# Rounding of the phase turns moved from the Pool engine to the Vector engine, with a double-buffered `whole` and its place in the preamble and step schedule

A Trainium2 kernel in raw Bass, reviewed for correctness before it was run.

## The reference

~~~python
import numpy as np
import jax
import jax.numpy as jnp
def _softmax(x, axis=-1):
    return jax.nn.softmax(x, axis=axis)
def _gelu(x):
    return jax.nn.gelu(x, approximate=True)
def _silu(x):
    return jax.nn.silu(x)
def _sigmoid(x):
    return jax.nn.sigmoid(x)
def _layernorm(x, axis=-1, eps=1e-05):
    m = jnp.mean(x, axis=axis, keepdims=True)
    v = jnp.var(x, axis=axis, keepdims=True)
    return (x - m) / jnp.sqrt(v + eps)
def _scatter_add(tgt, idx, src, axis=0):
    return tgt.at[idx].add(src)
def _segment_sum(src, seg, n):
    return jax.ops.segment_sum(src, seg, n)
kernel_name = 'mk_adaln_ffn_d1_seqx_r4_da1406'
def setup_inputs(seed: int=0):
    np.random.seed(seed)
    _w = jnp.asarray
    def _rec_inputs():
        import jax
        import jax.numpy as jnp
        _rk = jax.random.key(seed)
        x = -0.0003929 + 0.9999 * jax.random.normal(jax.random.fold_in(_rk, 1), (128, 64, 1024), jnp.float32)
        _lenS = 64 - jax.random.randint(jax.random.fold_in(_rk, 7), (128,), 0, max(1, 64 // 4) + 1, jnp.int32)
        _lenS2 = 64 - jax.random.randint(jax.random.fold_in(_rk, 8), (128,), 0, max(1, 64 // 4) + 1, jnp.int32)
        itok_B_8_3872 = jax.random.randint(jax.random.fold_in(_rk, 11), (128,), 8, 3873, jnp.int32)
        return (x, itok_B_8_3872)
    x, itok_B_8_3872 = _rec_inputs()
    def _L0_cond_setup():
        import math
        import jax, jax.numpy as jnp
        import numpy as np
        H, N, B, L = (64, 64, 16, 1024)
        DT_MIN, DT_MAX = (0.001, 0.1)
        def _get_kernel(log_dt, C, log_A_real, A_imag, length):
            Cc = C[..., 0] + 1j * C[..., 1]
            dt = jnp.exp(log_dt)
            A = -jnp.exp(log_A_real) + 1j * A_imag
            dtA = A * dt[:, None]
            P = dtA[:, :, None] * jnp.arange(length, dtype=jnp.float32)
            Cs = Cc * (jnp.exp(dtA) - 1.0) / A
            K = 2.0 * jnp.einsum('hn,hnl->hl', Cs, jnp.exp(P)).real
            return K
        key = jax.random.key(seed)
        ks = jax.random.split(key, 6)
        u = jax.random.normal(ks[0], (B, H, L), dtype=jnp.float32)
        length = jax.random.randint(ks[1], (B,), 0, L)
        log_dt = jax.random.uniform(ks[2], (H,), dtype=jnp.float32) * (math.log(DT_MAX) - math.log(DT_MIN)) + math.log(DT_MIN)
        C = jax.random.normal(ks[3], (H, N, 2), dtype=jnp.float32)
        log_A_real = jnp.log(0.5 * jnp.ones((H, N), dtype=jnp.float32))
        A_imag = math.pi * jnp.broadcast_to(jnp.arange(N, dtype=jnp.float32), (H, N))
        D = jax.random.normal(ks[4], (H,), dtype=jnp.float32)
        return {'u': u, 'length': length, 'log_dt': log_dt, 'C': C, 'log_A_real': log_A_real, 'A_imag': A_imag, 'D': D}
    _L0_cond_all = _L0_cond_setup()
    _L0_cond_in = {k: v for k, v in _L0_cond_all.items() if k in ('log_dt', 'C', 'log_A_real', 'A_imag', 'D')}
    del _L0_cond_all
    def _L0_ffn_setup():
        import jax, jax.numpy as jnp
        import numpy as np
        R = 16
        LORA_ALPHA = 16
        SCALING = LORA_ALPHA / R
        key = jax.random.key(seed)
        kx, kr, ka = jax.random.split(key, 3)
        B, S, D, DO, E = (4, 512, 1024, 1024, 8)
        x = jax.random.normal(kx, (B, S, D), dtype=jnp.float32)
        bound_r = 1.0 / np.sqrt(D)
        route_w = jax.random.uniform(kr, (E, D), jnp.float32, -bound_r, bound_r)
        bound_a = 1.0 / np.sqrt(D)
        A = jax.random.uniform(ka, (E, R, D), jnp.float32, -bound_a, bound_a)
        kb = jax.random.fold_in(key, 7)
        Bw = jax.random.normal(kb, (E, DO, R), dtype=jnp.float32) * 0.02
        return {'x': x, 'route_w': route_w, 'A': A, 'Bw': Bw}
    _L0_ffn_all = _L0_ffn_setup()
    _L0_ffn_in = {k: v for k, v in _L0_ffn_all.items() if k in ('route_w', 'A', 'Bw')}
    del _L0_ffn_all
    return {'x': x, 'itok_B_8_3872': itok_B_8_3872, 'L0_cond_log_dt': _L0_cond_in['log_dt'], 'L0_cond_C': _L0_cond_in['C'], 'L0_cond_log_A_real': _L0_cond_in['log_A_real'], 'L0_cond_A_imag': _L0_cond_in['A_imag'], 'L0_cond_D': _L0_cond_in['D'], 'L0_ffn_route_w': _L0_ffn_in['route_w'], 'L0_ffn_A': _L0_ffn_in['A'], 'L0_ffn_Bw': _L0_ffn_in['Bw']}
def reference(x, itok_B_8_3872, L0_cond_log_dt, L0_cond_C, L0_cond_log_A_real, L0_cond_A_imag, L0_cond_D, L0_ffn_route_w, L0_ffn_A, L0_ffn_Bw):
    import jax
    import jax.numpy as jnp
    def _L0_cond_ref(u, length, log_dt, C, log_A_real, A_imag, D):
        import math
        import jax, jax.numpy as jnp
        import numpy as np
        H, N, B, L = (64, 64, 16, 1024)
        DT_MIN, DT_MAX = (0.001, 0.1)
        def _get_kernel(log_dt, C, log_A_real, A_imag, length):
            Cc = C[..., 0] + 1j * C[..., 1]
            dt = jnp.exp(log_dt)
            A = -jnp.exp(log_A_real) + 1j * A_imag
            dtA = A * dt[:, None]
            P = dtA[:, :, None] * jnp.arange(length, dtype=jnp.float32)
            Cs = Cc * (jnp.exp(dtA) - 1.0) / A
            K = 2.0 * jnp.einsum('hn,hnl->hl', Cs, jnp.exp(P)).real
            return K
        Bq, Hq, Lq = u.shape
        mask = (jnp.arange(Lq) < length[:, None]).astype(u.dtype)
        u_m = u * mask[:, None, :]
        kernel = _get_kernel(log_dt, C, log_A_real, A_imag, Lq)
        n = 2 * Lq
        k_f = jnp.fft.rfft(kernel, n=n)
        u_f = jnp.fft.rfft(u_m, n=n)
        y = jnp.fft.irfft(u_f * k_f, n=n)[..., :Lq]
        y = y + u_m * D[:, None]
        return y * mask[:, None, :]
    def _L0_ffn_ref(x, route_w, A, Bw):
        import jax, jax.numpy as jnp
        import numpy as np
        R = 16
        LORA_ALPHA = 16
        SCALING = LORA_ALPHA / R
        logits = jnp.einsum('bsd,ed->bse', x, route_w)
        topk_v, topk_idx = jax.lax.top_k(logits, 1)
        E = logits.shape[-1]
        route_weight = jax.nn.one_hot(topk_idx[..., 0], E, dtype=logits.dtype) * topk_v
        h = jnp.einsum('bsd,erd->bser', x, A)
        wh = route_weight[..., None] * h
        out = jnp.einsum('bser,eor->bso', wh, Bw) * SCALING
        return out
    x = x + _L0_ffn_ref(_L0_cond_ref(x, itok_B_8_3872, L0_cond_log_dt, L0_cond_C, L0_cond_log_A_real, L0_cond_A_imag, L0_cond_D), L0_ffn_route_w, L0_ffn_A, L0_ffn_Bw)
    return x
_drawn_inputs = setup_inputs
def setup_inputs(seed=0):
    import zlib
    import numpy as np
    out = dict(_drawn_inputs(seed))
    spreads = {'L0_cond_log_A_real': (-0.6931471824645996, 0.2)}
    factors = {}
    for name, (base, spread) in spreads.items():
        noise = np.random.default_rng([zlib.crc32(name.encode()), seed]).standard_normal(out[name].shape)
        drawn = base * np.exp(spread * noise) if base else spread * noise
        out[name] = jnp.asarray(drawn.astype(out[name].dtype))
    for name, factor in factors.items():
        out[name] = (out[name] * factor).astype(out[name].dtype)
    return out
~~~

## The kernel before

This version passed the check below.

Parts that the change does not touch are left out, as marked.

~~~python
import concourse.bass as bass
import numpy as np
from concourse import mybir
from contextlib import ExitStack
F32 = mybir.dt.float32
F32R = mybir.dt.float32r
I32 = mybir.dt.int32
ALU = mybir.AluOpType
ACT = mybir.ActivationFunctionType
AX = mybir.AxisListType
P = 128
ROUND = 12582912.0
TURN = 6.283185
def conv_ffn_kernel(nc, x, lens, log_dt, Cw, log_A_real, A_imag, D, route_w, Aw, Bw, out):
    B, H, L = x.shape
    N = A_imag.shape[1]
    E, R, _ = Aw.shape
    ER = E * R
    NB = L // P
    NE = NB // 2
    Q = 2 * P
    NS = NE - 1
    NW = ER + E
    HALF = L // 2
# ... lines 25 to 27 left out
    with ctx:
        def sb(name, shape, dt=F32):
            return ctx.enter_context(nc.sbuf_tensor(name, shape, dt))
        def bank(name):
            return ctx.enter_context(nc.psum_tensor(name, [P, 512], F32))
        def sem(name):
            return ctx.enter_context(nc.semaphore(name))
        ident = sb("ident", [P, P])
        swap = sb("swap", [P, P])
        egrid = sb("egrid", [P, Q])
        grid16 = sb("grid16", [P, G16])
        desc = sb("desc", [P, E])
        quarter = sb("quarter", [P, 1])
        posn = sb("posn", [P, NB])
        lens_i = sb("lens_i", [P, P], I32)
        lens_f = sb("lens_f", [P, P])
        mask = sb("mask", [P, 2, NE, P])
        zeros = sb("zeros", [1, P])
        Dcol = sb("Dcol", [P, H])
        route_nat = sb("route_nat", [E, L])
        A_nat = sb("A_nat", [P, L])
        B_nat = sb("B_nat", [P, NB, ER])
        Wt = sb("Wt", [P, NB, NW])
        Bw_hi = sb("Bw_hi", [P, L], F32R)
        Bw_lo = sb("Bw_lo", [P, L], F32R)
        logs = sb("logs", [H, N + 1])
        A_im = sb("A_im", [H, N])
        C_nat = sb("C_nat", [H, N, 2])
        V, VH, VL, RHO = range(4)
        LR, BM, AM, BR, CK = range(5)
        pack1 = sb("pack1", [H, 4, 2, N])
        pack2 = sb("pack2", [H, 5, 2, N])
        tab1 = sb("tab1", [P, 4, H])
        tab2 = sb("tab2", [P, 5, H])
        FIRST_HEADS = 8
        MAG_PARTS = [slice(0, FIRST_HEADS), slice(FIRST_HEADS, H)]
        rho16 = sb("rho16", [P, H, G16])
        magP = sb("magP", [P, H, G16])
        magQ = sb("magQ", [P, H, G16])
        ex = sb("ex", [H, 5, 2 * N])
        exps = sb("exps", [H, N + 1])
        w = sb("w", [H, N])
        w12 = sb("w12", [H, N], F32R)
        w2 = sb("w2", [H, N])
        v12 = sb("v12", [H, N], F32R)
        tmp = sb("tmp", [H, 2, N])
        err = sb("err", [H, N])
        ptmp = sb("ptmp", [H, N])
        pair = sb("pair", [H, 2, 2, N])
        prod = sb("prod", [H, 2, 2, N])
        CL = sb("CL", [H, 2, N])
        QQ = sb("QQ", [H, 2, N])
        phase = sb("phase", [H, 2, N])
        rr = sb("rr", [H, 2 * N])
        er = sb("er", [H, 2 * N])
        sine = sb("sine", [H, 2, N])
        sine_half = sb("sine_half", [H, 2, N])
        cm1 = sb("cm1", [H, 2, N])
        xt = [sb(f"xt{s}", [P, L]) for s in range(4)]
        Xhi = [sb(f"Xhi{s}", [P, 2, HALF], F32R) for s in range(2)]
        Xlo = [sb(f"Xlo{s}", [P, 2, HALF], F32R) for s in range(2)]
        turns_h = [sb(f"turns_h{s}", [P, Q]) for s in range(2)]
        turns_t = [sb(f"turns_t{s}", [P, Q]) for s in range(2)]
        whole = sb("whole", [P, Q])
        frac1 = [sb(f"frac1_{s}", [P, Q]) for s in range(2)]
        frac2 = sb("frac2", [P, Q])
        fraction = [sb(f"fraction{s}", [P, Q]) for s in range(2)]
        wave = [sb(f"wave_{s}", [P, Q]) for s in range(2)]
        wave1 = sb("wave1", [P, Q])
        Grev = [sb(f"Grev{s}", [P, Q]) for s in range(2)]
        Ghi = [sb(f"Ghi{s}", [P, Q], F32R) for s in range(4)]
        Glo = [sb(f"Glo{s}", [P, Q], F32R) for s in range(4)]
        m1 = [sb(f"m1_{s}", [P, 2, P]) for s in range(2)]
        Mx = [sb(f"Mx{s}", [P, P + 1]) for s in range(2)]
        kcol = [sb(f"kcol{s}", [P, 2]) for s in range(2)]
        Bhi = [sb(f"Bhi{s}", [P, 2, P], F32R) for s in range(2)]
        Blo = [sb(f"Blo{s}", [P, 2, P], F32R) for s in range(2)]
        Traw = [sb(f"Traw{s}", [P, Q]) for s in range(2)]
        Thi = [sb(f"Thi{s}", [P, 2, P], F32R) for s in range(2)]
        Tlo = [sb(f"Tlo{s}", [P, 2, P], F32R) for s in range(2)]
        Sf = [sb(f"Sf{s}", [P, NS * P]) for s in range(2)]
        brought = sb("brought", [P, P])
        Shi = [sb(f"Shi{s}", [P, NS * P], F32R) for s in range(2)]
        Slo = [sb(f"Slo{s}", [P, NS * P], F32R) for s in range(2)]
        Y = sb("Y", [P, 2, NE, P])
        top = sb("top", [P, 1])
        rank = sb("rank", [P, E])
        best = sb("best", [P, 1])
        gate = sb("gate", [P, E])
        wh = sb("wh", [P, ER])
        whi = [sb(f"whi{s}", [P, P], F32R) for s in range(2)]
        wlo = [sb(f"wlo{s}", [P, P], F32R) for s in range(2)]
        ost = [sb(f"ost{s}", [P, L]) for s in range(2)]
        kdram = nc.dram_tensor("kdram", [2, P + Q], F32, kind="Internal").ap()
        psX = [bank("psXe"), bank("psXo")]
        psY = [bank("psYe"), bank("psYo")]
        psS = bank("psS")
        psZ = bank("psZ")
        psO = [bank("psO0"), bank("psO1")]
        psB = psO[0][:, :].rearrange("p (j w) -> p j w", j=2)[:, :, 0:P + 1]
        psWh = psZ[:, 256:256 + P]
        in_logs = sem("in_logs")
        in_par = sem("in_par")
        in_len = sem("in_len")
        in_D = sem("in_D")
        in_rw = sem("in_rw")
        in_A = sem("in_A")
        in_B = sem("in_B")
        pad_done = sem("pad_done")
        consts = sem("consts")
        cols_set = sem("cols_set")
        zero_row = sem("zero_row")
        v_set = sem("v_set")
        phases_done = sem("phases_done")
        sines_done = sem("sines_done")
        pack1_done = sem("pack1_done")
        pack2_done = sem("pack2_done")
        w_set = sem("w_set")
        g_set = sem("g_set")
        tabs_turned = sem("tabs_turned")
        tab_done = sem("tab_done")
# ... lines 149 to 159 left out
        o_out = [sem(f"o_out{s}") for s in range(2)]
        turns_done = sem("turns_done")
        whole_done = sem("whole_done")
        frac1_done = sem("frac1_done")
        frac2_done = sem("frac2_done")
        frac_done = sem("frac_done")
# ... lines 166 to 201 left out
        block = ctx.enter_context(nc.Block())
        class Head:
            def __init__(self, q, k, d):
                self.n = q * 4 + (k + d)
# ... lines 206 to 213 left out
        def run_steps(eng, step):
            for i in range(4):
                step(lambda d, i=i: Head(0, i, d))
            with eng.Fori(1, H // 4 - 1) as q:
                for k in range(4):
                    step(lambda d, k=k: Head(q, k, d))
            for i in range(H - 4, H + 1):
                step(lambda d, i=i: Head(i // 4, i % 4, d))
        def col(t, h):
            return t[:, bass.ds(h.n, 1)]
# ... lines 224 to 226 left out
        def _(sp):
# ... lines 228 to 252 left out
                             bass.AP(kdram.tensor, h.s2 * (P + Q), [[1, P], [1, Q]])
                             ).then_inc(t_in[h.s2], 16)
            def store(h):
                need(sp, added, h.n * 2 + 2)
                sp.dma_start(head_rows(out, h), ost[h.s2][:, :]).then_inc(o_out[h.s2], 16)
            def step(head):
                if head(2).there:
                    load_x(head(2))
                    turn_kernel(head(2))
                if head(-1).there:
                    store(head(-1))
            for n in range(2):
                load_x(Head(0, n, 0))
            for n in range(2):
                turn_kernel(Head(0, n, 0))
            run_steps(sp, step)
            for s in range(2):
                sp.wait_ge(o_out[s], 16 * (H // 2))
                sp.wait_ge(t_in[s], 16 * (H // 2))
        @block.gpsimd
        def _(pool):
            pool.memset(zeros[:, :], 0.0).then_inc(zero_row, 1)
            pool.memset(Dcol[:, :], 0.0).then_inc(zero_row, 1)
            pool.memset(ident[:, :], 0.0).then_inc(consts, 1)
            pool.memset(swap[:, :], 0.0).then_inc(consts, 1)
            pool.iota(egrid[:, :], pattern=[[-1, Q]], base=Q - 1, channel_multiplier=0,
                      allow_small_or_imprecise_dtypes=True).then_inc(consts, 1)
            pool.iota(grid16[:, :], pattern=[[-1, G16]], base=G16 - 1, channel_multiplier=0,
                      allow_small_or_imprecise_dtypes=True).then_inc(consts, 1)
            pool.iota(desc[:, :], pattern=[[-1, E]], base=E, channel_multiplier=0,
                      allow_small_or_imprecise_dtypes=True).then_inc(consts, 1)
            pool.iota(posn[:, :], pattern=[[P, NB]], base=0, channel_multiplier=1,
                      allow_small_or_imprecise_dtypes=True).then_inc(consts, 1)
            pool.wait_ge(consts, 6)
            pool.affine_select(out=ident[:, :], in_=ident[:, :], compare_op=ALU.not_equal, fill=1.0,
                               base=0, pattern=[[-1, P]], channel_multiplier=1).then_inc(consts, 1)
            pool.affine_select(out=swap[:, :], in_=swap[:, :], compare_op=ALU.not_equal, fill=1.0,
                               base=N, pattern=[[-1, P]], channel_multiplier=1).then_inc(consts, 1)
            pool.wait_ge(consts, 8)
            pool.affine_select(out=swap[:, :], in_=swap[:, :], compare_op=ALU.not_equal, fill=1.0,
                               base=-N, pattern=[[-1, P]], channel_multiplier=1).then_inc(consts, 1)
            def chain(ins, n=[0]):
                n[0] += 1
                ins.then_inc(g_set, 1)
                pool.wait_ge(g_set, n[0])
            pool.wait_ge(pack1_done, 1)
            v, vh, vln = (pack1[:, t, 0, :] for t in (V, VH, VL))
            for j, e in enumerate((1.0, float(Q))):
                g, t = phase[:, j, :], ptmp[:, :]
                chain(pool.tensor_scalar(t, v, e, ROUND, ALU.mult, ALU.add))
                chain(pool.tensor_scalar(t, t, 1.0, -ROUND, ALU.mult, ALU.add))
                chain(pool.tensor_scalar(g, vh, e, 0.0, ALU.mult, ALU.add))
                chain(pool.tensor_tensor(g, g, t, ALU.subtract))
                chain(pool.tensor_scalar(t, vln, e, 0.0, ALU.mult, ALU.add))
                chain(pool.tensor_tensor(g, g, t, ALU.subtract))
                pool.tensor_scalar(g, g, 0.5, -0.5, ALU.min, ALU.max).then_inc(phases_done, 1)
            def turn_parts(h):
                need(pool, turns_done, h.n * 2 + 2)
                need(pool, frac1_done, h.n)
                pool.tensor_scalar(whole[:, :], turns_t[h.s2][:, :], ROUND, -ROUND,
                                   ALU.add, ALU.add).then_inc(whole_done, 1)
                need(pool, whole_done, h.n + 1)
                need(pool, frac2_done, h.n - 1)
                pool.tensor_tensor(frac1[h.s2][:, :], whole[:, :], turns_h[h.s2][:, :],
                                   ALU.subtract).then_inc(frac1_done, 1)
            def g_table(h):
                need(pool, wave_done, h.n + 1)
                need(pool, grev_done, h.n)
                pool.tensor_tensor(
                    wave1[:, :].rearrange("p (a b) -> p a b", b=G16),
                    wave[h.s2][:, :].rearrange("p (a b) -> p a b", b=G16),
                    magP[:, bass.ds(h.n, 1), :].rearrange("p a (b c) -> p (a b) c", c=1)
                    .to_broadcast([P, G16, G16]), ALU.mult).then_inc(wave1_done, 1)
                need(pool, wave1_done, h.n + 1)
                need(pool, b_mm, h.n - 1)
                need(pool, ghi_done, h.n - 1)
                need(pool, glo_done, h.n - 1)
                pool.tensor_tensor(
                    Grev[h.s2][:, :].rearrange("p (a b) -> p a b", b=G16),
                    wave1[:, :].rearrange("p (a b) -> p a b", b=G16),
                    magQ[:, bass.ds(h.n, 1), :].to_broadcast([P, G16, G16]),
                    ALU.mult).then_inc(grev_done, 1)
            def g_lo(h):
                need(pool, ghi_done, h.n + 1)
                need(pool, y_mm, (h.n - 3) * 2)
                pool.tensor_tensor(Glo[h.s4][:, :], Grev[h.s2][:, ::-1], Ghi[h.s4][:, :].bitcast(F32),
                                   ALU.subtract).then_inc(glo_done, 1)
            def m_matrix(h):
                need(pool, m1_done, h.n * 2 + 2)
                need(pool, b_mm, h.n - 1)
                pool.tensor_tensor(Mx[h.s2][:, 0:P], m1[h.s2][:, 0, :], m1[h.s2][:, 1, :],
                                   ALU.add).then_inc(mx_done, 1)
            def t_lo(h):
                need(pool, thi_done, h.n + 1)
                need(pool, y_mm, (h.n - 1) * 2)
                pool.tensor_tensor(Tlo[h.s2][:, :, :].rearrange("p a b -> p (a b)"), Traw[h.s2][:, ::-1],
                                   Thi[h.s2][:, :, :].rearrange("p a b -> p (a b)").bitcast(F32),
                                   ALU.subtract).then_inc(tlo_done, 1)
            def s_lo(h):
                need(pool, shi_done, h.n + 1)
                need(pool, y_mm, (h.n - 1) * 2)
                pool.tensor_tensor(Slo[h.s2][:, :], Sf[h.s2][:, :], Shi[h.s2][:, :].bitcast(F32),
                                   ALU.subtract).then_inc(slo_done, 1)
            def step(head):
                if head(0).there:
                    s_lo(head(0))
                if head(3).there:
                    g_table(head(3))
                    m_matrix(head(3))
                if head(1).there:
                    t_lo(head(1))
                if head(3).there:
                    g_lo(head(3))
                if head(4).there:
                    turn_parts(head(4))
            first = [Head(0, n, 0) for n in range(4)]
            turn_parts(first[0])
            turn_parts(first[1])
            pool.wait_ge(mag_done, 2)
            g_table(first[0])
            g_table(first[1])
# ... lines 374 to 386 left out
        def _(act):
# ... lines 388 to 400 left out
            def turns(h):
                need(act, frac1_done, h.n - 1)
                need(act, whole_done, h.n - 1)
                act.activation(turns_h[h.s2][:, :], egrid[:, :], ACT.Identity,
                               scale=col(tab1[:, VH, :], h), bias=quarter[:, :]).then_inc(turns_done, 1)
                act.activation(turns_t[h.s2][:, :], egrid[:, :], ACT.Identity,
                               scale=col(tab1[:, V, :], h), bias=quarter[:, :]).then_inc(turns_done, 1)
            def sines(h):
                need(act, frac_done, h.n + 1)
# ... lines 410 to 453 left out
            def step(head):
# ... lines 455 to 472 left out
                if head(4).there:
                    turns(head(4))
            first = [Head(0, n, 0) for n in range(4)]
            act.wait_ge(tabs_turned, 1)
            act.activation(tab1[:, :, :], psY[0][:, 0:4 * H].rearrange("p (t h) -> p t h", h=H),
# ... lines 478 to 521 left out
        def _(dve):
# ... lines 523 to 534 left out
            def exp(o, a, w):
                v, k, r, p, t = (ex[:, j, 0:w] for j in range(5))
                TS(v, a, 88.0, -87.0, ALU.min, ALU.max)
                TS(k, v, 1.4426950408889634, ROUND, ALU.mult, ALU.add)
                TS(k, k, ROUND, None, ALU.subtract)
                STT(r, k, -0.693359375, v, ALU.mult, ALU.add)
                STT(r, k, 2.12194440e-4, r, ALU.mult, ALU.add)
                TS(p, r, 1.0 / 5040, None, ALU.mult)
                for c in (1 / 720, 1 / 120, 1 / 24, 1 / 6, 0.5, 1.0):
                    STT(p, p, c, r, ALU.add, ALU.mult)
                TS(t.bitcast(I32), k, 127.0, None, ALU.add)
                TS(t.bitcast(I32), t.bitcast(I32), 23, None, ALU.logical_shift_left)
                STT(o, p, 1.0, t, ALU.add, ALU.mult)
            dve.memset(quarter[0:N, :], -0.25).then_inc(cols_set, 1)
            dve.memset(quarter[N:P, :], 0.0).then_inc(cols_set, 1)
            dve.wait_ge(in_logs, 32)
            exp(exps[:, :], logs[:, :], N + 1)
            dve.wait_ge(in_par, 32)
            ar, dt, Ai = exps[:, 0:N], exps[:, N:N + 1], A_im[:, :]
            rho = pack1[:, RHO, 0, :]
            dve.tensor_scalar(w[:, :], Ai, dt, None, ALU.mult).then_inc(w_set, 1)
            TS(rr[:, 0:N], ar, dt, -1.0, ALU.mult, ALU.mult)
            dve.wait_ge(w_set, 1)
            inv = 1.0 / (2.0 * np.pi)
            c1 = float(np.round(inv * 2**14) / 2**14)
            c2 = float(np.round((inv - c1) * 2**27) / 2**27)
            c3 = float(inv - c1 - c2)
            v, vh, vln = (pack1[:, t, 0, :] for t in (V, VH, VL))
            dve.tensor_scalar(v, w[:, :], inv, None, ALU.mult).then_inc(w_set, 1)
            link(dve.tensor_copy(w12[:, :], w[:, :]))
            w1 = w12[:, :].bitcast(F32)
            dve.tensor_tensor(w2[:, :], w[:, :], w1, ALU.subtract).then_inc(w_set, 1)
            TS(err[:, :], w1, c1, None, ALU.mult)
            dve.wait_ge(w_set, 3)
            link(dve.tensor_copy(v12[:, :], v))
            dve.tensor_copy(vh, v12[:, :].bitcast(F32)).then_inc(w_set, 1)
            dve.tensor_copy(rho, rr[:, 0:N]).then_inc(w_set, 1)
            TT(err[:, :], v12[:, :].bitcast(F32), err[:, :], ALU.subtract)
            for part, c in ((w1, c2), (w2[:, :], c1), (w2[:, :], c2), (w1, c3)):
                STT(err[:, :], part, -c, err[:, :], ALU.mult, ALU.add)
            link(dve.tensor_copy(vln, err[:, :]))
            dve.wait_ge(w_set, 5)
            dve.tensor_copy(pack1[:, :, 1, :], pack1[:, :, 0, :]).then_inc(pack1_done, 1)
            TS(rr[:, N:2 * N], rr[:, 0:N], float(Q), None, ALU.mult)
            exp(er[:, :], rr[:, :], 2 * N)
            e1, e256 = er[:, 0:N], er[:, N:2 * N]
            dve.wait_ge(consts, 9)
            dve.wait_ge(tab_done, 1)
            def exponents(heads, n):
                dve.tensor_tensor(rho16[:, heads, :],
                                  tab1[:, RHO, heads].rearrange("p (h a) -> p h a", a=1).to_broadcast([P, n, G16]),
                                  grid16[:, :].rearrange("p (a g) -> p a g", a=1).to_broadcast([P, n, G16]),
                                  ALU.mult).then_inc(rho_done, 1)
            exponents(MAG_PARTS[0], FIRST_HEADS)
            den = tmp[:, 0, :]
            dve.tensor_tensor(tmp[:, 1, :], Ai, Ai, ALU.mult).then_inc(w_set, 1)
            TT(den, ar, ar, ALU.mult)
            dve.wait_ge(w_set, 6)
            TT(den, den, tmp[:, 1, :], ALU.add)
            link(dve.reciprocal(den, den))
            def fractions(h):
                need(dve, frac1_done, h.n + 1)
                need(dve, frac_done, h.n)
                dve.scalar_tensor_tensor(frac2[:, :], egrid[:, :], col(tab1[:, VL, :], h), frac1[h.s2][:, :],
                                         ALU.mult, ALU.add).then_inc(frac2_done, 1)
                need(dve, frac2_done, h.n + 1)
                need(dve, wave_done, h.n - 1)
                dve.tensor_scalar(fraction[h.s2][:, :], frac2[:, :], -0.5, 0.5,
                                  ALU.max, ALU.min).then_inc(frac_done, 1)
            first = [Head(0, n, 0) for n in range(3)]
            fractions(first[0])
            fractions(first[1])
            dve.wait_ge(sines_done, 2)
            STT(cm1[:, :, :], sine_half[:, :, :], -2.0, sine_half[:, :, :], ALU.mult, ALU.mult)
            nn, LL = pair[:, 0, :, :], pair[:, 1, :, :]
            dve.tensor_tensor(pack2[:, BR, 0, :], sine[:, 1, :], e256, ALU.mult).then_inc(w_set, 1)
            dve.tensor_tensor(nn[:, 1, :], e1, sine[:, 0, :], ALU.mult).then_inc(w_set, 1)
            dve.tensor_tensor(LL[:, 1, :], e1, sine[:, 0, :], ALU.mult).then_inc(w_set, 1)
            dve.scalar_tensor_tensor(pack2[:, LR, 0, :], cm1[:, 1, :], 1.0, e256,
                                     ALU.add, ALU.mult).then_inc(w_set, 1)
            TT(tmp[:, 1, :], e1, cm1[:, 0, :], ALU.mult)
            STT(nn[:, 0, :], e1, -1.0, tmp[:, 1, :], ALU.add, ALU.add)
            dve.wait_ge(w_set, 10)
            TS(LL[:, 0, :], nn[:, 0, :], 1.0, None, ALU.add)
            def times(o_re, o_im, a, b_re, b_im):
                dve.tensor_tensor(prod[:, 0, :, :], a, over(b_re), ALU.mult).then_inc(v_set, 1)
                dve.tensor_tensor(prod[:, 1, :, :], a, over(b_im), ALU.mult).then_inc(v_set, 1)
                count[0] += 2
                dve.wait_ge(v_set, count[0])
                dve.tensor_tensor(o_re, prod[:, 0, 0, :], prod[:, 1, 1, :], ALU.subtract).then_inc(v_set, 1)
                dve.tensor_tensor(o_im, prod[:, 0, 1, :], prod[:, 1, 0, :], ALU.add).then_inc(v_set, 1)
                count[0] += 2
                dve.wait_ge(v_set, count[0])
            def over(t):
                return t.rearrange("h (a n) -> h a n", a=1).to_broadcast([H, 2, N])
            times(CL[:, 0, :], CL[:, 1, :], C_nat[:, :, :].rearrange("h n c -> h c n"), nn[:, 0, :], nn[:, 1, :])
            times(QQ[:, 0, :], QQ[:, 1, :], CL[:, :, :], ar, Ai)
            STT(pack2[:, CK, :, :], QQ[:, :, :], -2.0, over(den), ALU.mult, ALU.mult)
            times(pack2[:, AM, 0, :], pack2[:, BM, 0, :], pack2[:, CK, :, :], LL[:, 0, :], LL[:, 1, :])
            dve.tensor_copy(pack2[:, 0:2, 1, :], pack2[:, 0:2, 0, :]).then_inc(pack2_done, 1)
            dve.tensor_scalar(pack2[:, 2:4, 1, :], pack2[:, 2:4, 0, :], -1.0, None,
                              ALU.mult).then_inc(pack2_done, 1)
            def x_lo(h, j):
                need(dve, xhi_done, h.n * 2 + j + 1)
                need(dve, y_mm, (h.n - 1) * 2)
                dve.tensor_tensor(eo(Xlo[h.s2], j), psX[j][:, :], eo(Xhi[h.s2], j).bitcast(F32),
                                  ALU.subtract).then_inc(xlo_done, 1)
            def route(h):
                need(dve, z_mm, h.n + 1)
                need(dve, gate_done, h.n)
                dve.reduce_max(top[:, :], psZ[:, 0:E], axis=AX.X).then_inc(top_done, 1)
                need(dve, top_done, h.n + 1)
                dve.scalar_tensor_tensor(rank[:, :], psZ[:, 0:E], top[:, :], desc[:, :],
                                         ALU.is_equal, ALU.mult).then_inc(rank_done, 1)
                need(dve, rank_done, h.n + 1)
                dve.reduce_max(best[:, :], rank[:, :], axis=AX.X).then_inc(best_done, 1)
                need(dve, best_done, h.n + 1)
                need(dve, wh_done, h.n)
                dve.tensor_scalar(gate[:, :], rank[:, :], best[:, :], top[:, :],
                                  ALU.is_equal, ALU.mult).then_inc(gate_done, 1)
                need(dve, gate_done, h.n + 1)
                need(dve, wh_turned, h.n)
                dve.tensor_tensor(wh[:, :].rearrange("p (e r) -> p e r", r=R),
                                  psZ[:, E:NW].rearrange("p (e r) -> p e r", r=R),
                                  gate[:, :].rearrange("p (e a) -> p e a", a=1)
                                  .to_broadcast([P, E, R]), ALU.mult).then_inc(wh_done, 1)
            def carry(h):
                need(dve, s0_copied, h.n + 1)
                for j in range(NS - 1):
                    need(dve, s_carried, h.n * 2 + j)
                    old, new = slice(j * P, (j + 1) * P), slice((j + 1) * P, (j + 2) * P)
                    for to, fr in ((slice(0, N), slice(N, P)), (slice(N, P), slice(0, N))):
                        dve.scalar_tensor_tensor(brought[to, :], Sf[h.s2][fr, old],
                                                 tab2[fr, BR, bass.ds(h.n, 1)], psS[to, new],
                                                 ALU.mult, ALU.add).then_inc(brought_done, 1)
                    need(dve, brought_done, h.n * 4 + j * 2 + 2)
                    dve.scalar_tensor_tensor(Sf[h.s2][:, new], Sf[h.s2][:, old], col(tab2[:, LR, :], h),
                                             brought[:, :], ALU.mult, ALU.add).then_inc(s_carried, 1)
            def b_lo(h):
                need(dve, bhi_done, h.n + 1)
                need(dve, s_mm, h.n - 1)
                dve.tensor_tensor(Blo[h.s2][:, :, :], psB[:, :, 0:P], Bhi[h.s2][:, :, :].bitcast(F32),
                                  ALU.subtract).then_inc(blo_done, 1)
            def w_lo(h):
                need(dve, whi_done, h.n + 1)
                need(dve, up_mm, (h.n - 1) * 2)
                dve.tensor_tensor(wlo[h.s2][:, :], psWh, whi[h.s2][:, :].bitcast(F32),
                                  ALU.subtract).then_inc(wlo_done, 1)
            def cut(h, j):
                need(dve, y_mm, h.n * 2 + j + 1)
                need(dve, z_mm, h.n)
                dve.tensor_tensor(Y[:, j, :, :].rearrange("p a b -> p (a b)"), psY[j][:, :],
                                  mask[:, j, :, :].rearrange("p a b -> p (a b)"),
                                  ALU.mult).then_inc(y_masked, 1)
            def add(h, j):
                need(dve, up_mm, h.n * 2 + j + 1)
                need(dve, x_in[h.s4], h.quarter * 16 + 16)
                need(dve, o_out[h.s2], h.half * 16)
                half = slice(j * 512, (j + 1) * 512)
                dve.tensor_tensor(ost[h.s2][:, half], psO[j][:, :], xt[h.s4][:, half],
                                  ALU.add).then_inc(added, 1)
            def step(head):
                if head(3).there:
                    fractions(head(3))
                if head(0).there:
                    carry(head(0))
                if head(-1).there:
                    route(head(-1))
                if head(1).there:
                    x_lo(head(1), 0)
                    x_lo(head(1), 1)
                if head(2).there:
                    b_lo(head(2))
                if head(-1).there:
                    w_lo(head(-1))
                if head(0).there:
                    cut(head(0), 0)
                    cut(head(0), 1)
                if head(-1).there:
                    add(head(-1), 0)
                    add(head(-1), 1)
            x_lo(first[0], 0)
            x_lo(first[0], 1)
            exponents(MAG_PARTS[1], H - FIRST_HEADS)
            b_lo(first[0])
            b_lo(first[1])
            fractions(first[2])
            dve.wait_ge(in_len, 16)
            link(dve.tensor_copy(lens_f[:, :], lens_i[:, :]))
            for c in range(NB):
                dve.tensor_scalar(mask[:, c % 2, c // 2, :], lens_f[:, :], posn[:, c:c + 1], None,
                                  ALU.is_gt).then_inc(mask_done, 1)
            for j in range(2):
                dve.wait_ge(bhi_set, j + 1)
                dve.tensor_tensor(Bw_lo[:, j * 512:(j + 1) * 512], psO[1][:, :] if j else psZ[:, :],
                                  Bw_hi[:, j * 512:(j + 1) * 512].bitcast(F32),
                                  ALU.subtract).then_inc(blo_set, 1)
            dve.wait_ge(mask_done, NB)
            dve.wait_ge(tab_done, 2)
            run_steps(dve, step)
        @block.tensor
        def _(pe):
            pe.wait_ge(consts, 9)
            pe.wait_ge(in_A, 16)
            pe.wait_ge(in_rw, 16)
            for c in range(NB):
                cols = slice((c % 4) * P, (c % 4 + 1) * P)
                pe.transpose(psO[c // 4][:, cols], A_nat[:, c * P:(c + 1) * P], ident[:, :])
            for c in range(NB):
                last = pe.transpose(psZ[:, c * E:(c + 1) * E], route_nat[:, c * P:(c + 1) * P],
                                    ident[0:E, 0:E])
            last.then_inc(w_turned, 1)
            def three(dst, pairs, first, last):
                n = 3 * len(pairs)
                i = 0
                for (ah, al), (bh, bl) in pairs:
                    for a, b in ((ah, bh), (ah, bl), (al, bh)):
                        mm = pe.matmul(dst, a, b, start=first and i == 0, stop=last and i == n - 1,
                                       skip_group_check=True)
                        i += 1
                return mm
            def turn_x(h, j):
                need(pe, x_in[h.s4], h.quarter * 16 + 16)
                need(pe, xhi_done, h.n * 2 - 1 + j)
                need(pe, xlo_done, h.n * 2 - 1 + j)
                for c in range(NE):
                    at = (2 * c + j) * P
                    last = pe.transpose(psX[j][:, c * P:(c + 1) * P], xt[h.s4][:, at:at + P], ident[:, :])
                last.then_inc(xt_done, 1)
            def project(h, j):
                need(pe, y_masked, h.n * 2 + j + 1)
                if isinstance(h.n, int) and h.n == 0:
                    pe.wait_ge(blo_set, 2)
                if j == 0:
                    need(pe, wlo_done, h.n)
                for c in range(NE):
                    last = pe.matmul(psZ[:, 0:NW], Y[:, j, c, :], Wt[:, 2 * c + j, :],
                                     start=(j == 0 and c == 0), stop=(j == 1 and c == NE - 1),
                                     skip_group_check=True)
                if j == 1:
                    last.then_inc(z_mm, 1)
            def bring(h):
                need(pe, xhi_done, h.n * 2 + 2)
                need(pe, xlo_done, h.n * 2 + 2)
                need(pe, bhi_done, h.n + 1)
                need(pe, blo_done, h.n + 1)
                need(pe, s_carried, h.n * 2)
                w = NS * P
                three(psS[:, 0:w],
                      [((Bhi[h.s2][:, j, :], Blo[h.s2][:, j, :]), (Xhi[h.s2][:, j, 0:w], Xlo[h.s2][:, j, 0:w]))
                       for j in range(2)], True, True).then_inc(s_mm, 1)
            def inputs(h):
                need(pe, added, (h.n - 3) * 2 - 1)
                need(pe, blo_done, h.n)
                need(pe, mx_done, h.n + 1)
                need(pe, kw_done, h.n + 1)
# ... lines 791 to 795 left out
            def within(h):
                need(pe, thi_done, h.n + 1)
                need(pe, tlo_done, h.n + 1)
                T = [(Thi[h.s2][:, j, :], Tlo[h.s2][:, j, :]) for j in range(2)]
                X = [(Xhi[h.s2][:, j, :], Xlo[h.s2][:, j, :]) for j in range(2)]
# ... lines 801 to 804 left out
            def from_states(h):
# ... lines 806 to 808 left out
                for j in range(2):
                    G = tuple(g[h.s4][:, j * P:(j + 1) * P] for g in (Ghi, Glo))
# ... lines 811 to 847 left out
            def turn_tables(pack, bank_, n):
# ... lines 849 to 851 left out
                last.then_inc(tabs_turned, 1)
            first = [Head(0, n, 0) for n in range(2)]
            pe.wait_ge(pack1_done, 1)
            turn_tables(pack1, psY[0], 4)
# ... lines 856 to 870 left out
_INS = ['x', 'itok_B_8_3872', 'L0_cond_log_dt', 'L0_cond_C', 'L0_cond_log_A_real', 'L0_cond_A_imag',
        'L0_cond_D', 'L0_ffn_route_w', 'L0_ffn_A', 'L0_ffn_Bw']
def kernel(**inputs):
# ... lines 874 to 879 left out
    for name in _INS:
        a = _np.ascontiguousarray(inputs[name])
        arrays[f"in_{name}_dram"] = a
        args.append(nc.dram_tensor(f"in_{name}_dram", a.shape, _mybir.dt.from_np(a.dtype), kind="ExternalInput").ap())
    shape = inputs['x'].shape
    args.append(nc.dram_tensor("out_0_dram", shape, _mybir.dt.float32, kind="ExternalOutput").ap())
# ... lines 886 to 889 left out
~~~

## The change

The Pool engine computes both the whole turns and the first fraction for every head. The change takes the rounding step off Pool and gives it to the Vector engine as `whole_turns`, leaving Pool only the subtraction in `turn_parts`. `whole` gets two buffers so the Vector engine can round one head while Pool still reads the previous one. The Vector engine rounds heads 0 to 3 in its preamble and head i+4 in step i, keeping the existing look-ahead.

~~~diff
--- before.py
+++ after.py
@@ -87,9 +87,9 @@
         Xhi = [sb(f"Xhi{s}", [P, 2, HALF], F32R) for s in range(2)]
         Xlo = [sb(f"Xlo{s}", [P, 2, HALF], F32R) for s in range(2)]
         turns_h = [sb(f"turns_h{s}", [P, Q]) for s in range(2)]
         turns_t = [sb(f"turns_t{s}", [P, Q]) for s in range(2)]
-        whole = sb("whole", [P, Q])
+        whole = [sb(f"whole{s}", [P, Q]) for s in range(2)]
         frac1 = [sb(f"frac1_{s}", [P, Q]) for s in range(2)]
         frac2 = sb("frac2", [P, Q])
         fraction = [sb(f"fraction{s}", [P, Q]) for s in range(2)]
         wave = [sb(f"wave_{s}", [P, Q]) for s in range(2)]
@@ -306,15 +306,11 @@
                 chain(pool.tensor_scalar(t, vln, e, 0.0, ALU.mult, ALU.add))
                 chain(pool.tensor_tensor(g, g, t, ALU.subtract))
                 pool.tensor_scalar(g, g, 0.5, -0.5, ALU.min, ALU.max).then_inc(phases_done, 1)
             def turn_parts(h):
-                need(pool, turns_done, h.n * 2 + 2)
-                need(pool, frac1_done, h.n)
-                pool.tensor_scalar(whole[:, :], turns_t[h.s2][:, :], ROUND, -ROUND,
-                                   ALU.add, ALU.add).then_inc(whole_done, 1)
                 need(pool, whole_done, h.n + 1)
                 need(pool, frac2_done, h.n - 1)
-                pool.tensor_tensor(frac1[h.s2][:, :], whole[:, :], turns_h[h.s2][:, :],
+                pool.tensor_tensor(frac1[h.s2][:, :], whole[h.s2][:, :], turns_h[h.s2][:, :],
                                    ALU.subtract).then_inc(frac1_done, 1)
             def g_table(h):
                 need(pool, wave_done, h.n + 1)
                 need(pool, grev_done, h.n)
@@ -591,8 +587,13 @@
             TT(den, ar, ar, ALU.mult)
             dve.wait_ge(w_set, 6)
             TT(den, den, tmp[:, 1, :], ALU.add)
             link(dve.reciprocal(den, den))
+            def whole_turns(h):
+                need(dve, turns_done, h.n * 2 + 2)
+                need(dve, frac1_done, h.n - 1)
+                dve.tensor_scalar(whole[h.s2][:, :], turns_t[h.s2][:, :], ROUND, ROUND,
+                                  ALU.add, ALU.subtract).then_inc(whole_done, 1)
             def fractions(h):
                 need(dve, frac1_done, h.n + 1)
                 need(dve, frac_done, h.n)
                 dve.scalar_tensor_tensor(frac2[:, :], egrid[:, :], col(tab1[:, VL, :], h), frac1[h.s2][:, :],
@@ -600,9 +601,11 @@
                 need(dve, frac2_done, h.n + 1)
                 need(dve, wave_done, h.n - 1)
                 dve.tensor_scalar(fraction[h.s2][:, :], frac2[:, :], -0.5, 0.5,
                                   ALU.max, ALU.min).then_inc(frac_done, 1)
-            first = [Head(0, n, 0) for n in range(3)]
+            first = [Head(0, n, 0) for n in range(4)]
+            whole_turns(first[0])
+            whole_turns(first[1])
             fractions(first[0])
             fractions(first[1])
             dve.wait_ge(sines_done, 2)
             STT(cm1[:, :, :], sine_half[:, :, :], -2.0, sine_half[:, :, :], ALU.mult, ALU.mult)
@@ -695,8 +698,10 @@
                                   ALU.add).then_inc(added, 1)
             def step(head):
                 if head(3).there:
                     fractions(head(3))
+                if head(4).there:
+                    whole_turns(head(4))
                 if head(0).there:
                     carry(head(0))
                 if head(-1).there:
                     route(head(-1))
@@ -717,8 +722,9 @@
             x_lo(first[0], 1)
             exponents(MAG_PARTS[1], H - FIRST_HEADS)
             b_lo(first[0])
             b_lo(first[1])
+            whole_turns(first[2])
             fractions(first[2])
             dve.wait_ge(in_len, 16)
             link(dve.tensor_copy(lens_f[:, :], lens_i[:, :]))
             for c in range(NB):
@@ -729,8 +735,9 @@
                 dve.tensor_tensor(Bw_lo[:, j * 512:(j + 1) * 512], psO[1][:, :] if j else psZ[:, :],
                                   Bw_hi[:, j * 512:(j + 1) * 512].bitcast(F32),
                                   ALU.subtract).then_inc(blo_set, 1)
             dve.wait_ge(mask_done, NB)
+            whole_turns(first[3])
             dve.wait_ge(tab_done, 2)
             run_steps(dve, step)
         @block.tensor
         def _(pe):
~~~

## The check

The check is the build for the chip, then a run in the instruction-level simulator with its race detector on. The run must end, and the outputs must be finite and agree with the reference within bounds. The ways it can end:

A. it passes
B. a data race: two accesses to the same memory (SBUF, PSUM or DRAM) that nothing orders, a PSUM bank conflict among them
C. a semaphore race: a wait that different increments can meet, or an increment or clear that is not ordered with a wait and can change what the wait sees
D. deadlock or hang: instructions wait on each other for ever, whether the build finds the cycle, the simulator stops, or the run times out
E. NaN or inf turns up in an output or on the way
F. wrong values: finite, but they differ from the reference by more than the check allows
G. a read of memory that was never written or still holds another tile's data, or an access out of bounds
H. the build refuses the kernel: no space, an operand or instruction that the hardware rules do not allow, or a check of the builder such as low-precision accumulation
I. the chip stops the program with an error

## The review, before the run

**Data ordering of the moved buffers.**
- `whole[s2]` is written by DVE and read by Pool. The read follows `need(pool, whole_done, h.n + 1)`. Reuse follows `need(dve, frac1_done, h.n - 1)`, meaning frac1 of head h-2 has finished. Two slots match a distance of two.
- `turns_t[s2]` is now read by DVE after `need(dve, turns_done, h.n * 2 + 2)`. ACT overwrites it only after `need(act, whole_done, h.n - 1)`, which now counts DVE's reads. Safe.
- `turns_h[s2]` is read by Pool, which lost its own `turns_done` wait. The order still holds through ACT, `turns_done`, DVE, `whole_done`, Pool. ACT's overwrite waits on `frac1_done`. Safe.
- `frac1[s2]` still waits on `frac2_done >= h-1`. Unchanged.

**Counts.** `whole_done` rises once per head from one engine, in order: heads 0 to 3 in the preamble, 4 to 63 in steps 0 to 59. No semaphore gains a second incrementing engine.

**Numerics and space.** (x + ROUND) - ROUND gives the same value as the old add of -ROUND. The old code already relied on an fp32 intermediate in a fused pair. One more `[P, 256]` fp32 buffer costs 1 KiB per partition. The listed buffers come to about 156 KiB, so the build has room.

**Preamble.** `whole_turns(first[0])` and `whole_turns(first[1])` sit directly before `fractions` calls that already needed the same turns. `whole_turns(first[3])` precedes only the `tab_done` wait and step 0, whose first operation needed turns(3) anyway.

`whole_turns(first[2])` follows `b_lo(first[1])`, which depends on Pool's `m_matrix(first[1])`. If the unshown Pool preamble calls `turn_parts(first[2])` earlier than that, this is a cycle too. It cannot be settled from the visible lines.

**Step schedule: the place to trust least.** DVE's step now starts:

`fractions(head(3))`, `whole_turns(head(4))`, `carry(head(0))`, `route(head(-1))`, …

ACT's step ends with `if head(4).there: turns(head(4))`; the next visible line is ACT's `first = [...]`. So turns(i+4) is the last thing ACT does in step i, and DVE asks for it near the start of its step i.

For step 0:
- DVE waits for `turns_done >= 10`. The four preamble heads give 8. The other two come from turns(4), at the end of ACT step 0.
- DVE has therefore not issued `carry(0)`, which raises `s_carried` to 2.
- Sf of head 0 is complete only after that carry. Its high part, counted by `shi_done`, must then be rounded into Shi.
- No DVE or Pool function shown writes Shi. Pool's `s_lo(head(0))` waits for `shi_done`. The rounding is therefore on ACT, in the unshown body.
- Pool uses it at `head(0)`, and DVE's `cut(head(0), 0)` needs `y_mm` of the same head. The natural place is ACT step 0, ahead of `turns(head(4))`.

The cycle is then: DVE holds before `carry(0)` for turns(4); ACT holds in the S rounding of head 0 for `s_carried >= 2`; turns(4) is queued behind that on ACT. Both queues are in order, so neither moves. Pool stops at `s_lo(0)`, and PE and SP soon follow.

From step 1 there is a likely second cycle. DVE's `w_lo(head(-1))` waits for `whi_done`, and that rounding needs `wh` from `route(head(-1))`, also behind `whole_turns(head(4))`.

The old code had no such edge. Pool's `turn_parts(head(4))` closed its step, and DVE used the result only at the start of step i+1. Double-buffering `whole` does not help, because the blocked wait is on the producer `turns`, not on a free slot. Placing `whole_turns(head(4))` at the end of DVE's step would restore the old order.

The one escape would be ACT rounding S of head i only in step i+1. Pool's order makes that improbable.

Chances: A 8%, B 2%, C 1%, D 85%, E 1%, F 1%, G 1%, H 1%, I 0%.

Forecast: D

## The result

The version deadlocked.

~~~text
DeadlockException: Deadlock detected!
simulate(): machine quiescent with 9 timeline(s) still parked — deadlock:
  core 0 I-1536: parked on SemWait { wait: SyncWait { sync_type: semaphore, id: 138, ant_name: Some("turns_done"), wait_mode: sem_ge_imm, wait_value: Some(10), wait_reg: None }, receive_overhead_ns: 11 }
  core 0 I-2491: parked on SemWait { wait: SyncWait { sync_type: semaphore, id: 164, ant_name: Some("shi_done"), wait_mode: sem_ge_imm, wait_value: Some(1), wait_reg: None }, receive_overhead_ns: 12 }
  core 0 I-363: parked on SemWait { wait: SyncWait { sync_type: semaphore, id: 164, ant_name: Some("shi_done"), wait_mode: sem_ge_imm, wait_value: Some(1), wait_reg: None }, receive_overhead_ns: 35 }
  core 0 I-365: parked on DeviceAcquire { device: Engine { engine: Pool, component: WAIT_STAGE }, role: OTHER, parts: DeviceParts { mask: 65535, mode: 0 } }
  core 0 I-758: parked on SemWait { wait: SyncWait { sync_type: semaphore, id: 163, ant_name: Some("s_carried"), wait_mode: sem_ge_imm, wait_value: Some(2), wait_reg: None }, receive_overhead_ns: 8 }
  core 0 I-760: parked on DeviceAcquire { device: Engine { engine: Activation, component: WAIT_STAGE }, role: OTHER, parts: DeviceParts { mask: 65535, mode: 0 } }
  core 0 I-762: parked on DeviceAcquire { device: Engine { engine: Activation, component: WAIT_STAGE }, role: OTHER, parts: DeviceParts { mask: 65535, mode: 0 } }
  core 0 I-764: parked on DeviceAcquire { device: Engine { engine: Activation, component: WAIT_STAGE }, role: OTHER, parts: DeviceParts { mask: 65535, mode: 0 } }
  core 0 I-77: parked on SemWait { wait: SyncWait { sync_type: semaphore, id: 152, ant_name: Some("kcol_done"), wait_mode: sem_ge_imm, wait_value: Some(6), wait_reg: None }, receive_overhead_ns: 0 }
  Core 0: ACT waits for DVE, DVE waits for ACT.
  The program has branches, so an instruction said to be still to come may never run.
  Core 0: ACT is stuck at I-758 (Activation, kernel.py:445): s_carried (Sem163) is 0 and must be >= 2. DVE I-1542 (TensorScalarPtr, kernel.py:674) would add 1, but comes 4 instructions after I-1536, where DVE is stuck; 23 more instructions would add to it.
  Core 0: DVE is stuck at I-1536 (EventSemaphore, just before kernel.py:594): turns_done (Sem138) is 8 and must be >= 10. ACT I-775 (Activation, kernel.py:400) would add 1, but comes 10 instructions after I-758, where ACT is stuck; 15 more instructions would add to it.
[cut]
~~~

## The repair

A later version passed the same check. Against the failing version:

~~~diff
--- before.py
+++ after.py
@@ -693,31 +693,31 @@
                 need(dve, up_mm, h.n * 2 + j + 1)
                 need(dve, x_in[h.s4], h.quarter * 16 + 16)
                 need(dve, o_out[h.s2], h.half * 16)
                 half = slice(j * 512, (j + 1) * 512)
                 dve.tensor_tensor(ost[h.s2][:, half], psO[j][:, :], xt[h.s4][:, half],
                                   ALU.add).then_inc(added, 1)
             def step(head):
                 if head(3).there:
                     fractions(head(3))
-                if head(4).there:
-                    whole_turns(head(4))
                 if head(0).there:
                     carry(head(0))
                 if head(-1).there:
                     route(head(-1))
                 if head(1).there:
                     x_lo(head(1), 0)
                     x_lo(head(1), 1)
                 if head(2).there:
                     b_lo(head(2))
                 if head(-1).there:
                     w_lo(head(-1))
+                if head(4).there:
+                    whole_turns(head(4))
                 if head(0).there:
                     cut(head(0), 0)
                     cut(head(0), 1)
                 if head(-1).there:
                     add(head(-1), 0)
                     add(head(-1), 1)
             x_lo(first[0], 0)
             x_lo(first[0], 1)
             exponents(MAG_PARTS[1], H - FIRST_HEADS)
~~~

## Which parts matter

Each of these was run through the same check:

- only the part of the repair at lines 702 to 703 (from `if head(4).there:`) of the failing version: deadlocked, as before
- only the part of the repair at lines 715 to 715 (from `if head(0).there:`) of the failing version: deadlocked, as before

## Why

**Code order on each engine.** On ACT, in step 0, the holder of `turns_done` comes later than the place where ACT parks. I-758 (kernel.py:445) waits for `s_carried` to be at least 2. I-775, which would add 1 to `turns_done`, comes "10 instructions after I-758". The visible end of ACT's step agrees with this: `if head(4).there:` / `turns(head(4))`.

On DVE the failing version has this order:

- `fractions(head(3))`
- `whole_turns(head(4))`
- `carry(head(0))`

I-1536, just before kernel.py:594, is the wait in `need(dve, turns_done, h.n * 2 + 2)`. I-1542 (kernel.py:674), which would raise `s_carried`, comes "4 instructions after I-1536".

**Who waits for whom.** DVE waits at I-1536 for an increment that ACT gives only after I-758. ACT waits at I-758 for increments that DVE gives only after I-1536. Neither engine can pass.

**The numbers.** `turns` adds 2 per head. Heads 0 to 3 in the preamble give 4 × 2 = 8, which is the printed value. `whole_turns` of head 4 needs 4 × 2 + 2 = 10. With L = 1024 and P = 128, NB is 8, NE is 4 and NS is 3. `for j in range(NS - 1)` therefore raises `s_carried` twice per head. The printed 0 shows that not even head 0's carry has run, so this is the first step.

The two entries parked on `shi_done` at value 1 are followers. Pool's `s_lo` of head 0 needs `h.n + 1` = 1, and DVE and Pool show no writer of `Shi`.

**Before the change.** Pool waited for `turns_done`, in `turn_parts(head(4))` at the end of its own step. DVE met the result only at `fractions(head(3))` of the next step. The change moved that wait onto the engine that runs `carry` and placed it before `carry`. The second `whole` buffer cannot help, because the missing event is `turns`, not a free slot.

**The repair.** It is a single move: `whole_turns(head(4))` goes from before `carry` to after `w_lo`, ahead of `cut`. `carry(head(0))` is now issued first, so `s_carried` reaches 2, ACT passes I-758 and reaches `turns(head(4))`, and DVE's wait is met. This removes the cycle itself. It does not merely quiet the check.

The part runs agree that both halves are needed.

- Adding the late call alone leaves the early one in front of `carry`.
- Removing the early call alone leaves heads from 4 on without any `whole_done` increment. Pool's `need(pool, whole_done, h.n + 1)` for head 4 wants 5, and only 4 are ever given.

The report says only that these runs deadlocked. The two mechanisms are read from the code.

The preamble calls, the two `whole` slots and the shortened `turn_parts` are unchanged in the passing version and have no part in the fault.

**Not settled.** The code at kernel.py:445 is left out, so that I-758 is the rounding into `Shi` is inferred. No run shows whether a place directly after `carry` would do. From step 1, `route` and `w_lo` may set up a similar cycle through `whi_done`; the failing run stopped before it could appear.

## On a chip

A chip would hang as well: the two waits can never be met, whatever the timing, because the ScalarE and VectorE queues are strict FIFO and each missing increment stands, on the engine that would give it, behind that engine's own wait. The Trainium skill's "Debugging Trainium Hangs" names an unsatisfiable set of semaphore waits as a cause of kernel hangs; the run on a chip itself is not run.

## The review in hindsight

The review was right in both letter and cause. The deciding step was to lay the two in-order steps side by side. ACT's step visibly ends with `turns(head(4))`, and DVE's step asks for it ahead of `carry(head(0))`. The review then computed 10 against 8 for `turns_done` and 2 for `s_carried`, the same numbers the tool prints.

It inferred that ACT rounds S in step 0, since neither DVE nor Pool shows a writer of `Shi` and Pool calls `s_lo(head(0))`. It named the one escape, a rounding delayed to step i+1. The report closes that escape: ACT is parked on `s_carried` before the instruction that would raise `turns_done`.

Its doubt about `whole_turns(first[2])` in the preamble did not come true. DVE had passed both later preamble calls when it parked at the wait for 10. The review left that point open rather than claiming it.

Its proposed place, the end of DVE's step, is later than the place that passed and is not run. Its second cycle through `whi_done` is neither confirmed nor refuted.

## What to carry to other kernels

When an operation moves from one in-order engine to another, its waits move with it and now hold back everything behind them on the new engine. For each moved wait, find where the producer's increment stands in its own step, and check that nothing ahead of it waits on work behind the moved wait. Extra buffers can relieve a wait for a free slot; they do nothing for a wait on a producer that is held by something other than a slot. Count the first step after the preamble with real values, since a look-ahead can carry the preamble through and fail there.
